# A change to a kernel

A Trainium2 kernel in raw Bass for eight cores. Each change is traced through the code before it is run; then its result is given, and at the end why.

## The inputs

From the reference program:

~~~python
kernel_name = 'mk_sandwich_d1_jaxref_2048_308333'
def setup_inputs(seed: int = 0):
    np.random.seed(seed)
    _w = jnp.asarray
    def _L0_attn_setup():
        import jax, jax.numpy as jnp
        import numpy as np
        B, S, DM = (2, 2048, 2048)
        H, KVH, HD = (16, 4, 128)
        REP = H // KVH
        ROPE_BASE = 10000.0
        EPS = 1e-06
        def _rope_tables(seq_len, dim):
            inv_freq = 1.0 / ROPE_BASE ** (jnp.arange(0, dim, 2, dtype=jnp.float32) / dim)
            t = jnp.arange(seq_len, dtype=jnp.float32)
            freqs = jnp.outer(t, inv_freq)
            emb = jnp.concatenate([freqs, freqs], -1)
            return (jnp.cos(emb), jnp.sin(emb))
        def _rotate_half(x):
            d = x.shape[-1] // 2
            return jnp.concatenate([-x[..., d:], x[..., :d]], axis=-1)
        key = jax.random.key(seed)
        k0, k1, k2, k3, k4 = jax.random.split(key, 5)
        w = lambda k, o, i: jax.random.normal(k, (o, i), jnp.float32) * (1.0 / np.sqrt(i))
        return {'x': jax.random.normal(k0, (B, S, DM), jnp.float32), 'Wq': w(k1, H * HD, DM), 'Wk': w(k2, KVH * HD, DM), 'Wv': w(k3, KVH * HD, DM), 'Wo': w(k4, DM, H * HD)}
    _L0_attn_in = _L0_attn_setup()
    def _L0_ffn_setup():
        import jax, jax.numpy as jnp
        import numpy as np
        EPS = 1e-08
        def _quantize(w):
            gamma = jnp.mean(jnp.abs(w))
            return jnp.clip(jnp.round(w / (gamma + EPS)), -1.0, 1.0)
        def _bitlinear(x, w):
            return jnp.matmul(x, _quantize(w).T)
        key = jax.random.key(seed)
        k1, k2, k3, k4 = jax.random.split(key, 4)
        d, h = (2048, 5632)
        x = jax.random.normal(k1, (4, 2048, d), dtype=jnp.float32)
        w1 = jax.random.normal(k2, (h, d), dtype=jnp.float32)
        w2 = jax.random.normal(k3, (h, d), dtype=jnp.float32)
        w3 = jax.random.normal(k4, (d, h), dtype=jnp.float32)
        return {'x': x, 'w1': w1, 'w2': w2, 'w3': w3}
    _L0_ffn_in = _L0_ffn_setup()
    _d = {
        "L0_attn_x": _L0_attn_in["x"],
        "L0_attn_Wq": _L0_attn_in["Wq"],
        "L0_attn_Wk": _L0_attn_in["Wk"],
        "L0_attn_Wv": _L0_attn_in["Wv"],
        "L0_attn_Wo": _L0_attn_in["Wo"],
        "L0_ffn_w1": _L0_ffn_in["w1"],
        "L0_ffn_w2": _L0_ffn_in["w2"],
        "L0_ffn_w3": _L0_ffn_in["w3"],
    }
    _x0 = _d["L0_attn_x"]
    _d["L0_attn_x"] = jax.random.normal(jax.random.fold_in(jax.random.key(seed), 1), (8, 2048, 2048), dtype=_x0.dtype)
    del _x0
    return _d
~~~

## The kernel

This version passes the check below. Parts that the changes do not touch are left out, as marked.

~~~python
import numpy as np
import ml_dtypes
from contextlib import ExitStack
import concourse.bass as bass
import concourse.mybir as mybir
from concourse.bass_utils import run_bass_kernel_spmd
from concourse.alu_op_type import AluOpType as OP
F32 = mybir.dt.float32
BF16 = mybir.dt.bfloat16
FP8 = mybir.dt.float8e4
AF = mybir.ActivationFunctionType
AXL = mybir.AxisListType
BF = ml_dtypes.bfloat16
S, D, HD = 2048, 2048, 128
NT = 16
HFF = 5632
NHC = HFF // 128
NW = HFF * D
# ... lines 19 to 24 stand in the diff
KF = 131072
VT = 147456
RING = 163840
WB = 180224
CS = 188416
TMP = 196608
FIX = 208896
W3Q = 65536
HIDO = 155648
QS = 188416
SB = 200704
SIG = 204800
HID0 = 163840
HID1 = 0
X1D = 24576
OD = 40960
class Pieces:
    def __init__(self):
        self.rows = []
        self.at = {}
# ... lines 45 to 51 stand in the diff
            self.at.setdefault(place, []).append(n)
            tot[eng] += 1
            self.cnt.append(dict(tot))
            if kind != "gam":
                self.cast[(kind, idx)] = tot[eng]
        def gamma(place, engs):
            for e in engs:
                k = next(gam, None)
                if k is not None:
                    put(place, e, "gam", k)
        for c in range(8):
            put(("x", 0), "A", "wv", c)
# ... lines 64 to 70 stand in the diff
            if 13 <= r < 17:
                strip = r - 13
            elif 29 <= r < 33:
                strip = 4 + r - 29
            elif 45 <= r < 49:
                strip = 8 + r - 45
            elif 56 <= r < 60:
                strip = 12 + r - 56
            if strip is not None:
                put(("u", r), "A", "wq", 2 * strip)
                put(("u", r), "A", "wq", 2 * strip + 1)
                gamma(("u", r), "D")
            elif r >= 68:
# ... lines 84 to 97 stand in the diff
PC = Pieces()
NPC = len(PC.rows)
NRA, NRD = PC.cnt[-1]["A"], PC.cnt[-1]["D"]
def q_unit(r):
    if r < 16:
        return r % 4, r // 4
# ... lines 104 to 122 stand in the diff
            sl = n % 2 if n < 4 else (n - 2) % 3
            seen[sl] += 1
            self.slot.append(sl)
            self.use.append(seen[sl])
            self.prev.append(last[sl])
            last[sl] = n
# ... lines 129 to 135 stand in the diff
def build_nc():
    nc = bass.Bass("TRN2", target_bir_lowering=False)
    def ext(name, shape, dt=F32):
        return nc.dram_tensor(name, shape, dt, kind="ExternalInput").ap()
    x0 = ext("x0", [S, D])
    wqk = ext("wqk", [20, 2, 128, 1024])
    wv = ext("wv", [8, 128, 1024])
    wo = ext("wo", [16, 2, 128, 1024])
    w1s = ext("w1s", [NHC, 128, 2048])
    w2s = ext("w2s", [NHC, 128, 2048])
    w3s = ext("w3s", [NHC, 128, 2048])
    cosd = ext("cosd", [128, S], BF16)
    sind = ext("sind", [128, S], BF16)
    cst = ext("cst", [128, 512], BF16)
    y = nc.dram_tensor("y", [S, D], F32, kind="ExternalOutput").ap()
    x1s = nc.dram_tensor("x1s", [S, D], F32, kind="Internal").ap()
    hids = nc.dram_tensor("hids", [8, 128, NHC, 256], BF16, kind="Internal").ap()
    with ExitStack() as ctx:
# ... lines 154 to 157 left out
        def sem(name):
            return ctx.enter_context(nc.semaphore(name))
        def f32(off, cols):
            return arena[:, off // 4:off // 4 + cols]
# ... lines 162 to 165 left out
        def bank(k, c0=0, n=512):
            t = psa if k < 4 else psb
            return t[:, 512 * (k % 4) + c0:512 * (k % 4) + c0 + n]
        def bank16(k):
            return bank(k).bitcast(BF16)
        def after(eng, s, n):
            if n > 0:
                eng.wait_ge(s, n)
# ... lines 174 to 192 left out
        gcol = f32(FIX + 1024, 220)
        onesf = f32(FIX + 1904, 128)
        stats = [f32(FIX + 2416 + 96 * n, 24) for n in range(2)]
        col = f32(FIX + 2608, 64)
        mv = [col[:, 2 * n:2 * n + 2] for n in range(2)]
        lnv = [col[:, 4 + n:5 + n] for n in range(2)]
        rstd = [col[:, 6 + n:7 + n] for n in range(2)]
        mv2, lnv2, rstd2 = col[:, 8:10], col[:, 10:11], col[:, 11:12]
        nmr = col[:, 12:13]
        eps_ln, eps_ln4, eps_at = col[:, 13:14], col[:, 14:15], col[:, 15:16]
        gsum = col[:, 16:19]
        thr = col[:, 20:26]
        wo_t = b16(XN, 16 * 2048).rearrange("p (c o) -> p c o", o=2048)
        ob = [f32(KF + 8192 * n, 2048) for n in range(2)]
        xr = [f32(VT + 8192 * n, 2048) for n in range(2)]
        cring = [f32(RING + 8192 * n, 2048) for n in range(3)]
# ... lines 209 to 214 stand in the diff
                b16(HID1, NHC * 256).rearrange("p (h t) -> p h t", t=256)]
        x1d = [f32(X1D + 8192 * n, 2048) for n in range(2)]
        od = [f32(OD + 8192 * n, 2048) for n in range(2)]
        def strip(g, h):
            if g == 3:
                return b16([WB, WB + 4096, KF, KF + 4096][h], 2048)
            return b16(49152 + 4096 * h, 2048)
        def unit_strip(r):
            return strip(None if r < 16 else (r - 16) // 16, r % 4)
        def qchunk(g, i):
            return q_all[:, 4 * g:4 * g + 4, 128 * i:128 * i + 128]
        def hv(ap):
            return ap.rearrange("p (h t) -> p h t", t=128)
        x_ld = [sem(f"x_ld{n}") for n in range(4)]
        c_ld = sem("cst_ld")
        cs_ld = sem("cossin_ld")
        r_ld = [sem(f"ring_ld{n}") for n in range(4)]
        r_act, r_dve = sem("ring_act"), sem("ring_dve")
        setup = sem("setup")
        a_bn, a_stat, a_ln, a_rstd = sem("a_bn"), sem("a_stat"), sem("a_ln"), sem("a_rstd")
        a_xn, a_tr, a_xnt = sem("a_xn"), sem("a_tr"), sem("a_xnt")
        a_pv, a_v = sem("a_pv"), sem("a_v")
        a_p, a_qb, a_cs, a_rot = sem("a_p"), sem("a_qb"), sem("a_cs"), sem("a_rot")
        a_exp, a_min, a_fin = sem("a_exp"), sem("a_min"), sem("a_fin")
        t_s, t_m, t_nd, t_ln, t_x = sem("t_s"), sem("t_m"), sem("t_nd"), sem("t_ln"), sem("t_x")
        t_o, t_sc, t_st = sem("t_o"), sem("t_sc"), sem("t_st")
        t_kt, t_ke = sem("t_kt"), sem("t_ke")
        xr_ld = [sem(f"xr_ld{n}") for n in range(2)]
        x1_st = [sem(f"x1_st{n}") for n in range(2)]
        b_u, b_cp, b_bn, b_st1, b_ln1 = sem("b_u"), sem("b_cp"), sem("b_bn"), sem("b_st1"), sem("b_ln1")
        b_r1, b_nm, b_xb, b_x1 = sem("b_r1"), sem("b_nm"), sem("b_xb"), sem("b_x1")
        b_bn2, b_st2, b_ln2, b_r2 = sem("b_bn2"), sem("b_st2"), sem("b_ln2"), sem("b_r2")
# ... lines 247 to 253 stand in the diff
        h_first = sem("hid_first")
        x1_ld = [sem(f"x1_ld{n}") for n in range(2)]
# ... lines 256 to 261 stand in the diff
        ND = [sum(parts(t) for t in range(k)) for k in range(NT + 1)]
        block = ctx.enter_context(nc.Block())
        @block.sync
        def _(sp):
            def load_piece(n):
                _, kind, k = PC.rows[n]
                if kind == "wv":
                    src = wv[k]
                elif kind == "wk":
                    src = wqk[k // 2, k % 2]
                elif kind == "wq":
                    src = wqk[4 + k // 2, k % 2]
                elif kind == "wo":
                    src = wo[k // 2, k % 2]
                else:
                    w = w1s if k < 88 else w2s
                    src = w[(k % 88) // 2, :, 1024 * (k % 2):1024 * (k % 2) + 1024]
                if n >= 4:
                    if PC.rows[n - 4][0] == "A":
                        sp.wait_ge(r_act, PC.cnt[n - 4]["A"])
                    else:
                        sp.wait_ge(r_dve, PC.cnt[n - 4]["D"])
                sp.dma_start(out=ring[n % 4], in_=src).then_inc(r_ld[n % 4], 16)
            def load_pieces(place):
                for n in PC.at.get(place, []):
                    load_piece(n)
            sp.dma_start(out=cst_t, in_=cst).then_inc(c_ld, 16)
            load_pieces(("x", 0))
            for i in range(1, NT):
                if i == 8:
                    sp.dma_start(out=cos_t, in_=cosd).then_inc(cs_ld, 16)
                if i == 9:
                    sp.dma_start(out=sin_t, in_=sind).then_inc(cs_ld, 16)
                load_pieces(("x", i))
            for r in range(NU):
                load_pieces(("u", r))
            for n in range(4):
                load_pieces(("t", n))
# ... lines 300 to 306 stand in the diff
                if p is None:
                    if SC.slot[n] < 2:
                        sp.wait_ge(r_act, NRA)
# ... lines 310 to 315 stand in the diff
                    sp.wait_ge(c_sgn, SC.signs[SC.rows[p]])
                sl = SC.slot[n]
                sp.dma_start(out=cring[sl], in_=src).then_inc(s_ld[sl], 16)
            for i in range(NT):
                load_pieces(("b", i))
            for n in range(len(SC.rows)):
                load_strip(n)
            def load_x1(t):
                if t < 2:
                    sp.wait_ge(c_u, len(UNITS))
                    sp.wait_ge(x1_st[t], 128)
                else:
                    sp.wait_ge(d_y, ND[t - 1])
                sp.dma_start(out=x1d[t % 2], in_=x1s[128 * t:128 * t + 128, :]).then_inc(x1_ld[t % 2], 16)
            sp.wait_ge(h_st[0], 16 * 20)
            sp.wait_ge(h_st[1], 16 * 20)
            sp.wait_ge(c_sgn, 2 * NHC + NHC)
            sp.dma_start(out=hbuf[0][:, 0:40], in_=hids[0, :, 0:40]).then_inc(h_first, 16)
            sp.wait_ge(h_st[0], 16 * 22)
            sp.wait_ge(h_st[1], 16 * 22)
            sp.dma_start(out=hbuf[0][:, 40:44], in_=hids[0, :, 40:44]).then_inc(h_ld[0], 16)
            load_x1(0)
            sp.dma_start(out=hbuf[1], in_=hids[1]).then_inc(h_ld[1], 16)
            load_x1(1)
            for t in range(2, NT):
                if t % 2 == 0 and t + 2 < NT:
                    sp.wait_ge(d_u, 4 * t)
                    sp.dma_start(out=hbuf[(t // 2 + 1) % 2], in_=hids[t // 2 + 1]).then_inc(
                        h_ld[(t // 2 + 1) % 2], 16)
                load_x1(t)
            sp.wait_ge(y_st[0], 16 * 8)
            sp.wait_ge(y_st[1], 16 * (7 + 4))
        @block.gpsimd
        def _(pool):
            for i in range(NT):
                after(pool, a_xn, i - 3)
# ... lines 352 to 355 left out
            for i in range(NT):
                pool.wait_ge(b_x1, i + 1)
                pool.dma_start(out=x1s[128 * i:128 * i + 128, :], in_=ob[i % 2]).then_inc(x1_st[i % 2], 16)
# ... lines 359 to 361 left out
            for hc in range(NHC):
                pool.wait_ge(c_hid, 4 * hc + 4)
                pool.dma_start(out=hids[:, :, hc, :].rearrange("a p t -> p a t"),
                               in_=hout[hc % 2].rearrange("p (a t) -> p a t", t=256)).then_inc(h_st[hc % 2], 16)
            for t in range(NT):
                n = D // parts(t)
# ... lines 368 to 372 left out
        def _(pe):
            def transposes(src, banks, s, first_wait):
                for half in range(2):
                    first_wait(half)
                    for k in range(8):
                        d = 8 * half + k
                        mm = pe.transpose(bank16(banks[half])[:, 128 * k:128 * k + 128],
                                          src[:, 128 * d:128 * d + 128], ident)
                    mm.then_inc(s, 1)
            def t1(i):
# ... lines 383 to 385 left out
                def banks_free(half):
                    after(pe, a_xnt, 2 * (i - 2) + half + 1)
                transposes(xnb[i % 2], (4, 5) if i % 2 == 0 else (6, 7), a_tr, banks_free)
            def v_unit(i):
                pe.wait_ge(a_xnt, 2 * i + 2)
                if i == 0:
                    pe.wait_ge(r_act, PC.cast[("wv", 7)])
                after(pe, a_v, i - 1)
                for d in range(16):
                    mm = pe.matmul(bank(i % 2), xn_all[:, i // 4, d, 128 * (i % 4):128 * (i % 4) + 128],
                                   wvb[:, 512 * d:512 * d + 512], start=(d == 0), stop=(d == 15))
                mm.then_inc(a_pv, 1)
# ... lines 398 to 402 left out
            def unit_mms(r, d0, d1):
                w = unit_strip(r)
                tb = q_unit(r)[1]
                for d in range(d0, d1):
                    mm = pe.matmul(bank(r % 2), w[:, 128 * d:128 * d + 128], xn_all[:, tb, d],
                                   start=(d == 0), stop=(d == 15))
                return mm
            def rot(r):
                pe.wait_ge(a_cs, r + 1)
                after(pe, a_fin, r)
                pe.matmul(bank(2), ident, qc, start=True, stop=False)
                pe.matmul(bank(2), perm, qs, start=False, stop=True).then_inc(a_rot, 1)
            def scores(j):
                g, i = j // 16, j % 16
                pe.wait_ge(a_fin, 16 + 16 * g + 4 * (i // 4) + 4)
                after(pe, t_m, j)
                pe.matmul(bank(3), kf_all[:, g, 128 * i:128 * i + 128], qchunk(g, i),
                          start=True, stop=True).then_inc(t_s, 1)
            def state(j):
# ... lines 422 to 428 left out
                pe.matmul(bank(6, 0, 128), kt, v_all[:, i, 128 * g:128 * g + 128],
                          start=(i == 0), stop=False, skip_group_check=True)
                pe.matmul(bank(6, 128, 128), kt, ones,
                          start=False, stop=False, skip_group_check=True).then_inc(t_sc, 1)
            def num_den(j):
                g, i = j // 16, j % 16
                pe.wait_ge(t_m, j + 1)
                after(pe, t_o, j)
                if i > 0:
                    pe.wait_ge(t_st, upd_count(j - 1))
                pe.matmul(bank(4), v_all[:, i, 128 * g:128 * g + 128], sm[j % 2],
                          start=True, stop=(i == 0))
                if i > 0:
                    pe.matmul(bank(4), st[(j - 1) % 2][:, 0:128], qchunk(g, i), start=False, stop=True)
                after(pe, t_x, j)
                mm = pe.matmul(bank(5), ones, sm[j % 2], start=True, stop=(i == 0))
                if i > 0:
                    mm = pe.matmul(bank(5), st[(j - 1) % 2][:, 128:256], qchunk(g, i),
                                   start=False, stop=True)
                mm.then_inc(t_nd, 1)
            def k_tokens(b):
                after(pe, t_ke, b)
                pe.wait_ge(a_fin, 16)
                for k in range(4):
                    i = 4 * (b % 4) + k
                    mm = pe.transpose(bank16(7)[:, 128 * k:128 * k + 128],
                                      kf_all[:, b // 4, 128 * i:128 * i + 128], ident)
                mm.then_inc(t_kt, 1)
            for r in range(NU):
                sidx, tb = q_unit(r)
                if r < 16:
                    pe.wait_ge(r_act, PC.cast[("wk", 2 * sidx + 1)])
                    pe.wait_ge(a_xnt, 8 * tb + 8)
                elif tb == 0:
                    pe.wait_ge(r_act, PC.cast[("wq", 2 * (sidx - 4) + 1)])
# ... lines 464 to 483 left out
            def wo_mm(i, oc, b, u):
                return pe.matmul(bank(BR[u % 6]), q_all[:, oc, 128 * i:128 * i + 128],
# ... lines 486 to 488 left out
            for n in range(7):
# ... lines 490 to 502 left out
                for oc in range(oc_next, oc_next + (4 if n == 6 else 2)):
                    pe.wait_ge(r_act, PC.cast[("wo", 2 * oc + 1)])
                    for b in ([0, 1, 3] if n == 0 else range(4)):
                        mm = wo_mm(0, oc, b, b)
                        if oc == 15:
                            mm.then_inc(b_u, 1)
                oc_next += 2
            def t2(i, banks):
                pe.wait_ge(b_xn, i + 1)
                def banks_free(half):
                    after(pe, b_xnt, 2 * (i - 1) + half + 1)
                transposes(xn2[i % 2], banks, b_tr, banks_free)
            xn2 = xnb
            for i in range(1, NT):
                if i == 1:
                    pe.wait_ge(t_o, 64)
                    pe.wait_ge(t_m, 64)
                for b in range(4):
                    u = 4 * i + b
                    after(pe, b_cp, u - 5)
                    for oc in range(16):
                        mm = wo_mm(i, oc, b, u)
                    mm.then_inc(b_u, 1)
                if i == 1:
                    pe.wait_ge(t_x, 64)
                    pe.wait_ge(t_st, 60)
# ... lines 529 to 565 stand in the diff
                return pe.matmul(bank(4 * (t % 2) + b), hbuf[(t // 2) % 2][:, hc, 128 * (t % 2):128 * (t % 2) + 128],
                                 w3q[:, hc, 512 * b:512 * b + 512], start=(hc == 0), stop=(hc == NHC - 1))
            for t in range(NT):
                if t == 0:
                    pe.wait_ge(c_sig, 4 * NHC)
                    pe.wait_ge(c_q, 3 * NHC)
                    pe.wait_ge(h_first, 16)
                    for hc in range(NHC):
                        if hc == 40:
                            pe.wait_ge(h_ld[0], 16)
                        for b in range(4):
                            mm = ffn2_mm(0, b, hc)
                            if hc == NHC - 1:
                                mm.then_inc(d_u, 1)
# ... lines 580 to 583 left out
                if t == 1:
                    pe.wait_ge(c_hid, 4 * NHC)
                for b in range(4):
                    after(pe, d_cp, 4 * (t - 2) + b + 1)
                    for hc in range(NHC):
                        mm = ffn2_mm(t, b, hc)
                    mm.then_inc(d_u, 1)
        @block.scalar
        def _(act):
            def use_pieces(place):
                for n in PC.of(place, "A"):
                    _, kind, k = PC.rows[n]
                    act.wait_ge(r_ld[n % 4], 16 * (n // 4 + 1))
                    src = ring[n % 4]
                    if kind == "gam":
                        act.activation(src, src, AF.Abs, accum_out=gcol[:, k:k + 1]).then_inc(r_act, 1)
                        continue
                    if kind == "wv":
                        dst = wvb[:, 1024 * k:1024 * k + 1024]
                    elif kind == "wk":
                        dst = strip(None, k // 2)[:, 1024 * (k % 2):1024 * (k % 2) + 1024]
                    elif kind == "wq":
# ... lines 606 to 608 left out
                        elif h < 2:
# ... lines 610 to 616 left out
                    act.copy(dst, src).then_inc(r_act, 1)
# ... lines 618 to 627 left out
            def copy_v(i):
                act.wait_ge(a_pv, i + 1)
                act.copy(v_all[:, i], bank(i % 2)).then_inc(a_v, 1)
# ... lines 631 to 642 left out
            def copy_qb(r):
                act.wait_ge(a_p, r + 1)
                after(act, a_cs, r - 1)
                act.copy(qb[r % 2], bank(r % 2)).then_inc(a_qb, 1)
            def exp_r(r):
                act.wait_ge(a_rot, r + 1)
                after(act, a_fin, r)
                act.activation(ex, bank(2), AF.Exp).then_inc(a_exp, 1)
            def recip(j):
                act.wait_ge(t_nd, j + 1)
                after(act, t_o, j)
                act.activation(rc, bank(5), AF.Ln, bias=eps_at).then_inc(t_ln, 1)
# ... lines 655 to 664 left out
            def copy_o(i, b):
                u = 4 * i + b
                act.wait_ge(b_u, u + 1)
                if b == 0:
                    if i < 2:
                        act.wait_ge(t_s, 64)
                    else:
                        act.wait_ge(x1_st[i % 2], 16 * (i // 2))
                        act.wait_ge(b_xn, i - 1)
                act.copy(ob[i % 2][:, 512 * b:512 * b + 512], bank(BR[u % 6])).then_inc(b_cp, 1)
# ... lines 675 to 683 left out
            def rstd_x1(i):
                act.wait_ge(b_st2, i + 1)
                act.activation(lnv2, mv2[:, 1:2], AF.Ln, bias=eps_ln4, scale=4.0).then_inc(b_ln2, 1)
                act.wait_ge(b_ln2, i + 1)
                act.activation(rstd2, lnv2, AF.Exp, scale=-0.5).then_inc(b_r2, 1)
            def evict2(i):
                for half in range(2):
                    act.wait_ge(b_tr, 2 * i + half + 1)
                    act.copy(q_all[:, 8 * half:8 * half + 8, 128 * i:128 * i + 128],
                             hv(bank16(((5, 6) if i < 15 else (3, 7))[half]))).then_inc(b_xnt, 1)
            def signs(row):
                kind, k = row
                n = SC.n[row]
                c = SC.signs[row]
# ... lines 698 to 713 stand in the diff
                after(act, c_q, c - 1)
                act.activation(sb, src, AF.Sign, bias=thr[:, 2 * w + 1:2 * w + 2]).then_inc(c_sgn, 1)
            for b in range(4):
                copy_o(0, b)
            use_pieces(("b", 0))
            for i in range(1, NT + 1):
                rstd_o(i - 1)
                if i >= 2:
                    evict2(i - 2)
                x_bias(i - 1)
                if i < NT:
                    copy_o(i, 0)
                    copy_o(i, 1)
                rstd_x1(i - 1)
                if i < NT:
                    copy_o(i, 2)
                    copy_o(i, 3)
                    use_pieces(("b", i))
                if i >= 14:
                    signs(("q", i - 14))
# ... lines 734 to 754 stand in the diff
                if b == 0:
                    after(act, y_st[t % 2], 16 * (t // 2))
                    if t < 2:
                        act.wait_ge(c_u, len(UNITS))
                act.copy(od[t % 2][:, 512 * b:512 * b + 512], bank(4 * (t % 2) + b)).then_inc(d_cp, 1)
            def rstd_d(t):
                act.wait_ge(d_st, t + 1)
                act.activation(lnv[0], mv[0][:, 1:2], AF.Ln, bias=eps_ln4).then_inc(d_ln, 1)
                act.wait_ge(d_ln, t + 1)
                act.activation(rstd[0], lnv[0], AF.Exp, scale=-0.5).then_inc(d_r, 1)
            def bias_d(t):
                act.wait_ge(d_nm, t + 1)
                act.wait_ge(x1_ld[t % 2], 16 * (t // 2 + 1))
                n = D // parts(t)
                for c in range(0, D, n):
# ... lines 770 to 781 left out
        def _(dve):
# ... lines 783 to 785 left out
            dve.memset(gcol, 0.0)
            dve.memset(onesf, 1.0).then_inc(setup, 1)
            def use_pieces(place):
                for n in PC.of(place, "D"):
                    k = PC.rows[n][2]
                    dve.wait_ge(r_ld[n % 4], 16 * (n // 4 + 1))
                    dve.reduce_sum(gcol[:, k:k + 1], ring[n % 4], axis=AXL.X,
                                   apply_absolute_value=True).then_inc(r_dve, 1)
            def bn(src, st_, b, s):
                return dve.bn_stats(st_[:, 6 * b:6 * b + 6], src[:, 512 * b:512 * b + 512]).then_inc(s, 1)
# ... lines 796 to 801 left out
            def norm1(i):
                dve.wait_ge(a_rstd, i + 1)
                after(dve, a_tr, 2 * (i - 1))
                dve.tensor_scalar(xnb[i % 2], xb[i % 4], mv[i % 2][:, 0:1], rstd[i % 2],
                                  OP.subtract, OP.mult).then_inc(a_xn, 1)
# ... lines 807 to 812 left out
            def cos_sin(r):
                tb = q_unit(r)[1]
# ... lines 815 to 817 left out
                after(dve, a_rot, r)
                dve.tensor_tensor(qc, qb[r % 2], cos_t[:, 512 * tb:512 * tb + 512], OP.mult)
                dve.tensor_tensor(qs, qb[r % 2], sin_t[:, 512 * tb:512 * tb + 512], OP.mult).then_inc(a_cs, 1)
            def clip(r):
                dve.wait_ge(a_exp, r + 1)
                dve.tensor_scalar(ex, ex, 1.0, None, OP.min).then_inc(a_min, 1)
            def elu1(r):
                sidx, tb = q_unit(r)
                dst = (kf_all[:, sidx] if sidx < 4 else q_all[:, sidx - 4])[:, 512 * tb:512 * tb + 512]
                dve.wait_ge(a_min, r + 1)
                dve.scalar_tensor_tensor(dst, bank(2), 1.0, ex, OP.add, OP.max).then_inc(a_fin, 1)
            def masked(j):
                dve.wait_ge(t_s, j + 1)
                after(dve, t_nd, j - 1)
                dve.tensor_tensor(hv(sm[j % 2]), hv(bank(3)),
                                  mask[:, None, :].to_broadcast([128, 4, 128]), OP.mult).then_inc(t_m, 1)
            def state_copy(j):
# ... lines 835 to 837 left out
                after(dve, t_nd, j)
                dve.tensor_copy(st[j % 2], bank(6, 0, 256)).then_inc(t_st, 1)
            def attn_out(j):
                dve.wait_ge(t_x, j + 1)
                dve.tensor_tensor(qchunk(j // 16, j % 16), hv(bank(4)), hv(rc), OP.mult).then_inc(t_o, 1)
            def k_tokens(b):
                dve.wait_ge(t_kt, b + 1)
                after(dve, t_sc, upd_count(4 * b - 5) if b >= 2 else 0)
# ... lines 846 to 864 left out
            def stat_o(i, b):
                dve.wait_ge(b_cp, 4 * i + b + 1)
                bn(ob[i % 2], stats[0], b, b_bn)
            def aggr_o(i):
                dve.wait_ge(b_bn, 4 * i + 4)
                dve.bn_aggr(mv[0], stats[0]).then_inc(b_st1, 1)
            def neg_mean(i):
                dve.wait_ge(b_r1, i + 1)
                dve.tensor_scalar(nmr, mv[0][:, 0:1], rstd[0], -1.0, OP.mult, OP.mult).then_inc(b_nm, 1)
            def x1_tile(i):
                dve.wait_ge(b_xb, i + 1)
                dve.scalar_tensor_tensor(ob[i % 2], ob[i % 2], rstd[0], xr[i % 2],
                                         OP.mult, OP.add).then_inc(b_x1, 1)
                dve.wait_ge(b_x1, i + 1)
                for b in range(4):
# ... lines 880 to 885 stand in the diff
                    dve.wait_ge(b_tr, 2 * (i - 1))
                else:
                    dve.wait_ge(a_p, NU)
                dve.tensor_scalar(xnb[i % 2], ob[i % 2], mv2[:, 0:1], rstd2,
                                  OP.subtract, OP.mult).then_inc(b_xn, 1)
            for b in range(3):
                stat_o(0, b)
            use_pieces(("b", 0))
            for i in range(1, NT + 1):
                stat_o(i - 1, 3)
                aggr_o(i - 1)
                neg_mean(i - 1)
                x1_tile(i - 1)
                if i < NT:
                    stat_o(i, 0)
                    stat_o(i, 1)
                norm2(i - 1)
                if i < NT:
# ... lines 904 to 921 stand in the diff
                    dve.tensor_tensor(qst[s % 3], qst[s % 3], sb, OP.add).then_inc(c_q, 1)
            def add_signs(row):
                dve.wait_ge(c_sgn, SC.signs[row])
                dst = qst[row[1] % 3] if row[0] == "q" else w3q[:, row[1]]
# ... lines 926 to 962 stand in the diff
                bn(od[t % 2], stats[0], b, d_bn)
            def finish(t):
                dve.wait_ge(d_bn, 4 * t + 4)
                dve.bn_aggr(mv[0], stats[0]).then_inc(d_st, 1)
                dve.wait_ge(d_r, t + 1)
                dve.tensor_scalar(nmr, mv[0][:, 0:1], rstd[0], -1.0, OP.mult, OP.mult).then_inc(d_nm, 1)
                n = D // parts(t)
                for k in range(parts(t)):
                    dve.wait_ge(d_xb, ND[t] + k + 1)
                    dve.scalar_tensor_tensor(od[t % 2][:, n * k:n * k + n], od[t % 2][:, n * k:n * k + n],
                                             rstd[0], x1d[t % 2][:, n * k:n * k + n],
                                             OP.mult, OP.add).then_inc(d_y, 1)
            for t in range(NT):
                for b in range(4):
# ... lines 977 to 979 left out
def _host_pack(Wq, Wk, Wv, Wo, w1, w2, w3):
# ... lines 981 to 987 left out
    w1p = np.ascontiguousarray(
        f(w1).reshape(NHC, 128, 16, 128).transpose(0, 3, 2, 1)).reshape(NHC, 128, 2048)
    w2p = np.ascontiguousarray(
        f(w2).reshape(NHC, 128, 16, 128).transpose(0, 3, 2, 1)).reshape(NHC, 128, 2048)
    w3p = np.ascontiguousarray(f(w3).reshape(D, NHC, 128).transpose(1, 2, 0))
# ... lines 993 to 1007 left out
def kernel(L0_attn_x, L0_attn_Wq, L0_attn_Wk, L0_attn_Wv, L0_attn_Wo,
# ... lines 1009 to 1014 left out
    shared = dict(wqk=wqk, wv=wvp, wo=wop, w1s=w1p, w2s=w2p, w3s=w3p, cosd=cos, sind=sin, cst=cst)
    in_maps = [dict(x0=np.ascontiguousarray(x[c]), **shared) for c in range(8)]
    res = run_bass_kernel_spmd(nc, in_maps, core_ids=list(range(8)))
    return np.stack([np.asarray(r["y"], np.float32) for r in res.results], 0)
~~~

## The check

Each version is built for the chip and then run in the instruction-level simulator with its race detector on. The run must end, and the outputs must be finite and agree with the reference within bounds. A version can fail by a data race, a semaphore race, a deadlock, NaN or inf, wrong values, a read of memory that it has not written, or a refusal by the build. The simulator fills memory that was never written with NaN and refuses most reads of bytes that still belong to an earlier tile.

## Change 1, to the kernel above

~~~diff
--- before.py
+++ after.py
@@ -19,6 +19,8 @@
 EPS_LN, EPS_ATT, EPS_Q = 1e-5, 1e-6, 1e-8
 NU = 80
 LAG = 22
+NA = 10
+NW2A = 28
 ARENA_F32 = 52984
 Q0 = 0
 XN = 65536
@@ -45,7 +47,7 @@
         self.cnt = []
         self.cast = {}
         tot = {"A": 0, "D": 0}
-        gam = iter(range(176))
+        gam = iter(range(88 + 2 * NW2A))
         def put(place, eng, kind, idx):
             n = len(self.rows)
             self.rows.append((eng, kind, idx))
@@ -64,7 +66,7 @@
         for i in range(1, NT):
             if 4 <= i < 12:
                 put(("x", i), "A", "wk", i - 4)
-            if i >= 6:
+            if i >= 8:
                 gamma(("x", i), "A")
         for r in range(NU):
             strip = None
@@ -84,14 +86,14 @@
                 put(("u", r), "A", "wo", 2 * (r - 68))
                 put(("u", r), "A", "wo", 2 * (r - 68) + 1)
             elif r >= LAG and r % 2:
-                gamma(("u", r), "ADA")
+                gamma(("u", r), "A")
             else:
                 gamma(("u", r), "AD")
         for n in range(4):
             put(("t", n), "A", "wo", 24 + 2 * n)
             put(("t", n), "A", "wo", 25 + 2 * n)
         for i in range(NT):
-            gamma(("b", i), "ADA")
+            gamma(("b", i), "ADA" if i % 2 == 0 else "AD")
         assert next(gam, None) is None
     def of(self, place, eng):
         return [n for n in self.at.get(place, []) if self.rows[n][0] == eng]
@@ -104,19 +106,35 @@
     return 4 + 4 * ((r - 16) // 16) + r % 4, (r // 4) % 4
 def upd_count(j):
     return 15 * (j // 16) + min(j % 16 + 1, 15)
-UNITS = [(0, 0), (0, 1), (0, 2), (1, 0), (1, 1), (1, 2), (0, 3), (1, 3)]
-for _s in range(2, 2 * NHC):
+SEQ = ([2 * h for h in range(NA)] + [2 * h + 1 for h in range(NA)] + list(range(2 * NA, 2 * NHC)))
+POS = {s: p for p, s in enumerate(SEQ)}
+UNITS = [(0, 0), (0, 1), (0, 2), (2, 0), (2, 1), (2, 2), (0, 3), (2, 3)]
+for _s in SEQ[2:]:
     UNITS += [(_s, _t) for _t in range(4)]
 UIDX = {u: n for n, u in enumerate(UNITS)}
-G3_AT = {h: [k for k in range(3 * h, 3 * h + 3) if k < NHC] for h in range(15)}
-Q3_AT = {16 + h: [2 * h, 2 * h + 1] for h in range(22)}
+GATES = [(s // 2, t) for s, t in UNITS if s % 2 == 0]
+GIDX = {g: n for n, g in enumerate(GATES)}
+def unit_bank(s, tb):
+    return 4 * ((s // 2 if s // 2 < NA else s) % 2) + tb
+PREV_USER = {}
+_last = {}
+for _u in UNITS:
+    PREV_USER[_u] = _last.get(unit_bank(*_u))
+    _last[unit_bank(*_u)] = _u
+NG2 = NHC - NW2A
+G2_AT = {p: [NW2A + 2 * p, NW2A + 2 * p + 1] for p in range(NG2 // 2)}
+G3_AT = {p: [k for k in range(3 * (p - 10) // 2, 3 * (p - 9) // 2) if k < NHC] for p in range(10, 40)}
+P_G2, P_G3 = 8, 40
+Q3_AT = {p: [p - 42] for p in range(42, 42 + NHC)}
 class Strips:
     def __init__(self):
         self.rows = [("q", 0), ("q", 1), ("q", 2), ("q", 3)]
-        for h in range(NHC):
-            self.rows += [("g", k) for k in G3_AT.get(h, [])]
-            self.rows += [("w", k) for k in Q3_AT.get(h, [])]
-            self.rows += [("q", 2 * h + 4 + k) for k in range(2) if h + 2 < NHC]
+        for p in range(2 * NHC):
+            self.rows += [("h", k) for k in G2_AT.get(p, [])]
+            self.rows += [("g", k) for k in G3_AT.get(p, [])]
+            self.rows += [("w", k) for k in Q3_AT.get(p + 1, [])]
+            if p + 4 < 2 * NHC:
+                self.rows.append(("q", p + 4))
         self.slot, self.use, self.prev = [], [], []
         seen, last = [0, 0, 0], [None, None, None]
         for n in range(len(self.rows)):
@@ -129,7 +147,7 @@
         self.n = {row: n for n, row in enumerate(self.rows)}
         self.signs, c = {}, 0
         for row in self.rows:
-            if row[0] != "g":
+            if row[0] in "qw":
                 c += 1
                 self.signs[row] = c
 SC = Strips()
@@ -209,6 +227,7 @@
         qst = [b16(QS + 4096 * n, 2048) for n in range(3)]
         sb = b16(SB, 2048)
         sig = [f32(SIG + 2048 * n, 512) for n in range(2)]
+        gate = [f32(W3Q + 8192 * n, 2048) for n in range(NA)]
         hout = [b16(HIDO + 4096 * n, 2048) for n in range(2)]
         w3q = f8(W3Q, NHC * 2048).rearrange("p (h o) -> p h o", o=2048)
         hbuf = [b16(HID0, NHC * 256).rearrange("p (h t) -> p h t", t=256),
@@ -247,7 +266,7 @@
         b_xn, b_tr, b_xnt = sem("b_xn"), sem("b_tr"), sem("b_xnt")
         g_sum, g_mm, g_thr = sem("g_sum"), sem("g_mm"), sem("g_thr")
         s_ld = [sem(f"strip_ld{n}") for n in range(3)]
-        c_sgn, c_q, c_g3 = sem("c_sgn"), sem("c_q"), sem("c_g3")
+        c_sgn, c_q, c_g2, c_g3 = sem("c_sgn"), sem("c_q"), sem("c_g2"), sem("c_g3")
         c_u, c_sig, c_hid = sem("c_u"), sem("c_sig"), sem("c_hid")
         h_st = [sem(f"hid_st{n}") for n in range(2)]
         h_ld = [sem(f"hid_ld{n}") for n in range(2)]
@@ -256,6 +275,10 @@
         d_u, d_cp, d_bn, d_st, d_ln = sem("d_u"), sem("d_cp"), sem("d_bn"), sem("d_st"), sem("d_ln")
         d_r, d_nm, d_xb, d_y = sem("d_r"), sem("d_nm"), sem("d_xb"), sem("d_y")
         y_st = [sem(f"y_st{n}") for n in range(2)]
+        def gate_tile(hc, tb):
+            if hc < NA:
+                return gate[hc][:, 512 * tb:512 * tb + 512]
+            return sig[(4 * hc + tb) % 2]
         BR = [0, 1, 2, 7, 3, 4]
         def parts(t):
             return 4 if t == NT - 1 else 1
@@ -300,7 +323,9 @@
             def load_strip(n):
                 kind, k = SC.rows[n]
                 if kind == "q":
-                    src = (w1s if k % 2 == 0 else w2s)[k // 2]
+                    src = (w1s if SEQ[k] % 2 == 0 else w2s)[SEQ[k] // 2]
+                elif kind == "h":
+                    src = w2s[k]
                 else:
                     src = w3s[k]
                 p = SC.prev[n]
@@ -310,6 +335,8 @@
                         sp.wait_ge(r_dve, NRD)
                     else:
                         sp.wait_ge(b_tr, 32)
+                elif SC.rows[p][0] == "h":
+                    sp.wait_ge(c_g2, SC.rows[p][1] - NW2A + 1)
                 elif SC.rows[p][0] == "g":
                     sp.wait_ge(c_g3, SC.rows[p][1] + 1)
                 else:
@@ -529,37 +556,43 @@
                 if i == 13:
                     pe.wait_ge(b_xnt, 24)
                     pe.wait_ge(g_sum, 1)
-                    pe.matmul(bank(5, 0, 2), onesf, gsum[:, 0:2], start=True, stop=True).then_inc(g_mm, 1)
+                    pe.matmul(bank(5, 0, 1), onesf, gsum[:, 0:1], start=True, stop=True).then_inc(g_mm, 1)
                     pe.wait_ge(g_thr, 1)
                 t2(i - 1, (5, 6))
             for s, tb in UNITS:
-                hc, k = s // 2, s % 2
-                if (s, tb) == (1, 1):
+                p = POS[s]
+                if (s, tb) == (2, 1):
                     t2(15, (3, 7))
                 if (s, tb) == (0, 0):
                     pe.wait_ge(b_xnt, 24)
-                if (s, tb) == (1, 1):
+                if (s, tb) == (2, 1):
                     pe.wait_ge(b_xnt, 30)
                 if (s, tb) == (0, 3):
                     pe.wait_ge(b_xnt, 32)
-                if s == 0:
-                    if tb < 3:
-                        pe.wait_ge(b_cp, 61 + tb)
+                if s == 0 and tb < 3:
+                    pe.wait_ge(b_cp, 61 + tb)
                 if tb == 0:
-                    pe.wait_ge(c_q, SC.signs[("q", s)])
-                if hc >= 1:
-                    if k == 0:
-                        pe.wait_ge(c_sig, 4 * (hc - 1) + tb + 1)
+                    pe.wait_ge(c_q, SC.signs[("q", p)])
+                prev = PREV_USER[(s, tb)]
+                if prev is not None:
+                    if prev[0] % 2 == 0:
+                        pe.wait_ge(c_sig, GIDX[(prev[0] // 2, tb)] + 1)
                     else:
-                        pe.wait_ge(c_hid, 4 * (hc - 1) + tb + 1)
-                if hc == 15 and k == 0 and tb == 2:
-                    pe.wait_ge(c_hid, 4 * (hc - 1) + 1)
+                        pe.wait_ge(c_hid, 4 * (prev[0] // 2) + tb + 1)
+                if p == P_G2 and tb == 2:
+                    pe.wait_ge(c_sig, GIDX[(p - 1, 0)] + 1)
                     pe.wait_ge(g_sum, 2)
+                    pe.matmul(bank(4, 0, 1), onesf, gsum[:, 1:2], start=True, stop=True).then_inc(g_mm, 1)
+                if p == P_G2 + 1 and tb == 0:
+                    pe.wait_ge(g_thr, 2)
+                if p == P_G3 and tb == 2:
+                    pe.wait_ge(c_hid, 4 * (p // 2 - 1) + 1)
+                    pe.wait_ge(g_sum, 3)
                     pe.matmul(bank(4, 0, 1), onesf, gsum[:, 2:3], start=True, stop=True).then_inc(g_mm, 1)
-                if hc == 15 and k == 1 and tb == 0:
-                    pe.wait_ge(g_thr, 2)
+                if p == P_G3 + 1 and tb == 0:
+                    pe.wait_ge(g_thr, 3)
                 for d in range(16):
-                    mm = pe.matmul(bank(4 * k + tb), qst[s % 3][:, 128 * d:128 * d + 128],
+                    mm = pe.matmul(bank(unit_bank(s, tb)), qst[p % 3][:, 128 * d:128 * d + 128],
                                    q_all[:, d, 512 * tb:512 * tb + 512], start=(d == 0), stop=(d == 15))
                 mm.then_inc(c_u, 1)
             def ffn2_mm(t, b, hc):
@@ -698,16 +731,19 @@
                 act.wait_ge(s_ld[SC.slot[n]], 16 * SC.use[n])
                 src = cring[SC.slot[n]]
                 if kind == "q":
-                    w = k % 2
+                    w = SEQ[k] % 2
                     if k == 0:
                         act.wait_ge(g_thr, 1)
+                    if k == NA:
+                        act.wait_ge(g_thr, 2)
                     if k >= 3:
-                        act.wait_ge(c_u, max(UIDX[(k - 3, t)] for t in range(4)) + 1)
+                        act.wait_ge(c_u, max(UIDX[(SEQ[k - 3], t)] for t in range(4)) + 1)
                     dst = qst[k % 3]
                 else:
                     w = 2
                     if k == 0:
-                        act.wait_ge(g_thr, 2)
+                        act.wait_ge(g_thr, 3)
+                        act.wait_ge(c_hid, 4 * NA)
                     dst = w3q[:, k]
                 act.activation(dst, src, AF.Sign, bias=thr[:, 2 * w:2 * w + 1],
                                saturate=False if kind == "w" else None)
@@ -734,21 +770,27 @@
             def sigmoid(hc, tb):
                 n = 4 * hc + tb
                 act.wait_ge(c_u, UIDX[(2 * hc, tb)] + 1)
-                after(act, c_hid, n - 1)
-                act.activation(sig[n % 2], bank(tb), AF.Sigmoid).then_inc(c_sig, 1)
+                if hc >= NA:
+                    act.wait_ge(c_hid, n - 1)
+                if (hc, tb) in ((8, 0), (9, 0)):
+                    act.wait_ge(x1_st[hc - 8], 128)
+                act.activation(gate_tile(hc, tb), bank(unit_bank(2 * hc, tb)), AF.Sigmoid).then_inc(c_sig, 1)
+            for tb in range(3):
+                sigmoid(0, tb)
             evict2(15)
-            for hc in range(NHC):
-                for tb in range(2):
-                    sigmoid(hc, tb)
-                if hc == 0:
-                    signs(("q", 3))
-                else:
-                    for k in range(2):
-                        if hc + 1 < NHC:
-                            signs(("q", 2 * hc + 2 + k))
-                for tb in range(2, 4):
-                    sigmoid(hc, tb)
-                for k in Q3_AT.get(hc, []):
+            for hc, tb in GATES[3:8]:
+                sigmoid(hc, tb)
+            for p in range(1, 2 * NHC):
+                gate_here = p >= 2 and SEQ[p] % 2 == 0
+                if gate_here:
+                    sigmoid(SEQ[p] // 2, 0)
+                    sigmoid(SEQ[p] // 2, 1)
+                if p + 2 < 2 * NHC:
+                    signs(("q", p + 2))
+                if gate_here:
+                    sigmoid(SEQ[p] // 2, 2)
+                    sigmoid(SEQ[p] // 2, 3)
+                for k in Q3_AT.get(p, []):
                     signs(("w", k))
             def copy_d(t, b):
                 act.wait_ge(d_u, 4 * t + b + 1)
@@ -880,6 +922,12 @@
                     bn(ob[i % 2], stats[1], b, b_bn2)
                 dve.wait_ge(b_bn2, 4 * i + 4)
                 dve.bn_aggr(mv2, stats[1]).then_inc(b_st2, 1)
+            def threshold(w, bk, n):
+                dve.wait_ge(g_mm, n)
+                dve.tensor_scalar(thr[:, 2 * w:2 * w + 1], bank(bk, 0, 1), 0.5 / NW, 0.5 * EPS_Q,
+                                  OP.mult, OP.add)
+                dve.tensor_scalar(thr[:, 2 * w + 1:2 * w + 2], bank(bk, 0, 1), -0.5 / NW, -0.5 * EPS_Q,
+                                  OP.mult, OP.add).then_inc(g_thr, 1)
             def norm2(i):
                 dve.wait_ge(b_r2, i + 1)
                 if i >= 2:
@@ -904,18 +952,12 @@
                     stat_o(i, 2)
                     use_pieces(("b", i))
                 if i == 12:
-                    dve.wait_ge(r_act, NRA)
-                    dve.wait_ge(r_dve, NRD)
-                    dve.reduce_sum(gsum[:, 0:1], gcol[:, 0:88], axis=AXL.X)
-                    dve.reduce_sum(gsum[:, 1:2], gcol[:, 88:176], axis=AXL.X).then_inc(g_sum, 1)
+                    last = max(n for n in range(NPC) if PC.rows[n][1:] == ("gam", 87))
+                    dve.wait_ge(r_act, PC.cnt[last]["A"])
+                    dve.wait_ge(r_dve, PC.cnt[last]["D"])
+                    dve.reduce_sum(gsum[:, 0:1], gcol[:, 0:88], axis=AXL.X).then_inc(g_sum, 1)
                 if i == 13:
-                    dve.wait_ge(g_mm, 1)
-                    for w in range(2):
-                        for sgn in range(2):
-                            f = 0.5 - sgn
-                            ins = dve.tensor_scalar(thr[:, 2 * w + sgn:2 * w + sgn + 1], bank(5, w, 1),
-                                                    f / NW, f * EPS_Q, OP.mult, OP.add)
-                    ins.then_inc(g_thr, 1)
+                    threshold(0, 5, 1)
                 if i >= 14:
                     s = i - 14
                     dve.wait_ge(c_sgn, SC.signs[("q", s)])
@@ -926,37 +968,44 @@
                 dve.tensor_tensor(dst, dst, sb, OP.add,
                                   saturate=None if row[0] == "q" else False).then_inc(c_q, 1)
             def hidden(hc, tb):
-                n = 4 * hc + tb
                 dve.wait_ge(c_u, UIDX[(2 * hc + 1, tb)] + 1)
-                dve.wait_ge(c_sig, n + 1)
+                dve.wait_ge(c_sig, GIDX[(hc, tb)] + 1)
                 if tb == 0:
                     after(dve, h_st[hc % 2], 16 * (hc // 2))
-                dve.tensor_tensor(hout[hc % 2][:, 512 * tb:512 * tb + 512], bank(4 + tb), sig[n % 2],
-                                  OP.mult).then_inc(c_hid, 1)
-            for hc in range(NHC):
-                hidden(hc, 0)
-                hidden(hc, 1)
-                if hc == 0:
-                    add_signs(("q", 3))
-                else:
-                    for k in range(2):
-                        if hc + 1 < NHC:
-                            add_signs(("q", 2 * hc + 2 + k))
-                hidden(hc, 2)
-                hidden(hc, 3)
-                for k in G3_AT.get(hc, []):
-                    n = SC.n[("g", k)]
-                    dve.wait_ge(s_ld[SC.slot[n]], 16 * SC.use[n])
-                    dve.reduce_sum(gcol[:, 176 + k:177 + k], cring[SC.slot[n]], axis=AXL.X,
-                                   apply_absolute_value=True).then_inc(c_g3, 1)
-                if hc == 14:
+                dve.tensor_tensor(hout[hc % 2][:, 512 * tb:512 * tb + 512], bank(unit_bank(2 * hc + 1, tb)),
+                                  gate_tile(hc, tb), OP.mult).then_inc(c_hid, 1)
+            def abs_sum(row, c, done):
+                n = SC.n[row]
+                dve.wait_ge(s_ld[SC.slot[n]], 16 * SC.use[n])
+                dve.reduce_sum(gcol[:, c:c + 1], cring[SC.slot[n]], axis=AXL.X,
+                               apply_absolute_value=True).then_inc(done, 1)
+            for p in range(2 * NHC):
+                hc, value = SEQ[p] // 2, SEQ[p] % 2 == 1
+                if value:
+                    hidden(hc, 0)
+                    hidden(hc, 1)
+                if p >= 1 and p + 2 < 2 * NHC:
+                    add_signs(("q", p + 2))
+                if value:
+                    hidden(hc, 2)
+                    hidden(hc, 3)
+                for k in G2_AT.get(p, []):
+                    abs_sum(("h", k), 88 + 2 * NW2A + k - NW2A, c_g2)
+                for k in G3_AT.get(p, []):
+                    abs_sum(("g", k), 176 + k, c_g3)
+                if p == P_G2 - 1:
+                    dve.wait_ge(r_act, NRA)
+                    dve.wait_ge(r_dve, NRD)
+                    dve.wait_ge(c_g2, NG2)
+                    dve.reduce_sum(gsum[:, 1:2], gcol[:, 88:176], axis=AXL.X).then_inc(g_sum, 1)
+                if p == P_G2:
+                    threshold(1, 4, 2)
+                if p == P_G3 - 1:
                     dve.wait_ge(c_g3, NHC)
                     dve.reduce_sum(gsum[:, 2:3], gcol[:, 176:220], axis=AXL.X).then_inc(g_sum, 1)
-                    dve.wait_ge(g_mm, 2)
-                    dve.tensor_scalar(thr[:, 4:5], bank(4, 0, 1), 0.5 / NW, 0.5 * EPS_Q, OP.mult, OP.add)
-                    dve.tensor_scalar(thr[:, 5:6], bank(4, 0, 1), -0.5 / NW, -0.5 * EPS_Q,
-                                      OP.mult, OP.add).then_inc(g_thr, 1)
-                for k in Q3_AT.get(hc, []):
+                if p == P_G3:
+                    threshold(2, 4, 3)
+                for k in Q3_AT.get(p, []):
                     add_signs(("w", k))
             def stat_d(t, b):
                 dve.wait_ge(d_cp, 4 * t + b + 1)
~~~

### Trace

1. The hunks, in order.
- Constants `NA = 10`, `NW2A = 28`.
- The gamma iterator shrinks to 88 + 56 = 144 pieces, and three placements thin out.
- `SEQ`, `POS`, `UNITS`, `GIDX`, `unit_bank`, `PREV_USER`, `G2_AT`, `G3_AT`, `P_G2 = 8`, `P_G3 = 40` and `Q3_AT` are new or redefined; `Strips` gains rows of kind "h".
- Signs are counted for "q" and "w" rows only.
- Buffer `gate`: ten fp32 tiles of 8192 bytes at W3Q; semaphore `c_g2`; helper `gate_tile`.
- Sync: the source of "q" follows `SEQ`, "h" loads w2 strips, a slot last used by "h" waits on `c_g2`.
- PE: threshold matmuls split three ways (bank 5 at i == 13, bank 4 at p = 8 and p = 40); waits by `PREV_USER`.
- ACT `signs`: waits `g_thr` 1, 2 and 3 at k = 0, k = NA and w row 0. The sigmoid loop is reordered.
- DVE: `threshold`, `abs_sum`, and a new loop over p.

2. Does the piece count reach 144? Loop x gives i = 8..15, 8 pieces. Loop u has 16 strip units at one piece each, 12 units r >= 68 with none, 17 odd non-strip units from 23 to 67 with "A", and 35 others with "AD": 16 + 17 + 70 = 103. That makes 111. Loop b offers 8*3 + 8*2 = 40, so 151 are offered against 144, and `assert next(gam, None) is None` holds. Column 87 falls inside loop u, well before the i == 12 sum.

3. Are columns 88 to 175 whole? Pieces 88..143 cover w2 strips 0..27 in halves. `abs_sum(("h", k), 88 + 2 * NW2A + k - NW2A, c_g2)` puts k = 28 in column 144 and k = 43 in 159. Columns 160..175 stay at `dve.memset(gcol, 0.0)`. The sum is complete.

4. Gate tiles: 65536 + 10*8192 = 147456. Tiles 0..7 lie on `wo_t` (65536..131072), tiles 8 and 9 on `ob[0]` and `ob[1]` at KF. PE reads `wo_t` before it starts UNITS, and the Trainium skill states that matmuls complete in program order, so the `c_u` wait of sigmoid orders the overwrite. For `ob`, `act.wait_ge(x1_st[hc - 8], 128)` covers eight stores of 16 each; the DVE reads of `ob` by `norm2` precede the transposes that PE waited for. W rows reuse the bytes after `act.wait_ge(c_hid, 4 * NA)`, when all ten gates are consumed. No conflict.

5. Strip ring. Rows n = 0..3 are q0..q3 in slots 0, 1, 0, 1. For p = 0..7, n = 4 + 3p is an "h" in slot 2, n = 5 + 3p an "h" in slot 0, n = 6 + 3p is q(p+4) in slot 1. At p = 0: h28 (n = 4) is the first use of slot 2, h29 (n = 5) follows q2 and waits c_sgn 3, q4 (n = 6) follows q3 and waits c_sgn 4. At p = 7: h42 (n = 25) follows h40, h43 (n = 26) follows h41, and q11 (n = 27) follows q10. From p = 1 on, the h loads wait on `c_g2`, which DVE raises at the p before. The sixteen h sums can finish by p = 7.

6. First trips of the new order. UNITS begins (0,0), (0,1), (0,2), (2,0), then `t2(15, (3, 7))` before (2,1). ACT runs `sigmoid(0, 0..2)`, `evict2(15)`, then GATES[3:8] = (1,0), (1,1), (1,2), (0,3), (1,3), matching PE's order. At p = 1 ACT issues signs q3, which waits for c_u 7 (unit (0,3) at index 6); DVE issues add_signs q3. PE at p = 2 needs q2, already added at i = 16. These progress.

7. The p = 8 threshold on PE. Position 8 is s = 16, hc 8, banks 0..3. At tb == 2 PE waits `c_sig` for gate (7, 0), which frees bank 4 (hc 7 uses banks 4..7), and `g_sum` 2, then writes bank 4 and raises g_mm to 2. `g_sum` 2 comes from DVE at p == 7 after `dve.wait_ge(c_g2, NG2)`. PE reaches p = 8 with q8, which DVE adds at p = 6. So g_mm reaches 2.

8. Who raises g_thr to 2, and when? DVE, at `if p == P_G2: threshold(1, 4, 2)`, that is in trip p = 8. In the loop body this line stands after `if p >= 1 and p + 2 < 2 * NHC: add_signs(("q", p + 2))`. At p = 8 that call is `add_signs(("q", 10))`. Does its wait need g_thr 2?

9. `add_signs` opens with `dve.wait_ge(c_sgn, SC.signs[row])`. No "w" row precedes q10: the first is added when Q3_AT.get(p + 1) is nonempty, at p = 41. So signs[("q", 10)] = 11. Only `signs` increments `c_sgn`, once per call: q0, q1, q2 in the i loop (i = 14, 15, 16), then q3 at p = 1 up to q9 at p = 7, which makes 10. The eleventh is ACT's `signs(("q", 10))` at p = 8.

10. In that call k = 10 = NA, so `if k == NA: act.wait_ge(g_thr, 2)` stands before both Sign activations. SEQ[10] = 1, the first value strip, so w = 1 needs w2's threshold. ACT waits for DVE's threshold(1); DVE waits first for ACT's c_sgn 11. The raw program's DVE stream has its wait ahead of the threshold instructions, and the Trainium skill states that the VectorE queue is strict FIFO. Could g_thr reach 2 otherwise? Its increments are in `threshold` only: threshold(0, 5, 1) gives 1, threshold(1, 4, 2) gives 2. No other source. The cycle is closed.

11. Do the rest follow it? PE completes p = 8, stops at p = 9 tb 0 on `pe.wait_ge(g_thr, 2)`, and sync stops at q11 on c_sgn 11. Nothing breaks the cycle. By contrast the third threshold at p = 40 precedes the first w row at p = 42 in ACT and DVE, so that one is ordered.

12. Other places. PREV_USER for s = 1 (p = 10, banks 0..3) names s = 16 and waits on its `c_sig`; from p = 20 on, banks alternate by s % 2 and prior users are found in the same way. The `hidden` sigmoid guard `act.wait_ge(c_hid, n - 1)` applies for hc >= 10. No earlier fault shows.

13. Weighing: nothing before p = 8 fails, and the circular wait between DVE's add_signs q10 and ACT's g_thr 2 wait holds on every schedule. The forecast is a deadlock in the FFN's first phase, met before any output tile is stored.

Verdict before the run: it deadlocks (chance of passing: 3 in 100).

### Result

The version deadlocked.

~~~text
DeadlockException: Deadlock detected!
simulate(): machine quiescent with 5 timeline(s) still parked — deadlock:
  Core 0: DVE waits for ACT, ACT waits for DVE.
  Core 0: DVE is stuck at I-19882 (EventSemaphore, just before kernel.py:968): c_sgn (Sem165) is 10 and must be >= 11. ACT I-16716 (Activation, kernel.py:751) would add 1, but comes 4 instructions after I-16712, where ACT is stuck; 121 more instructions would add to it.
  Core 0: ACT is stuck at I-16712 (EventSemaphore, just before kernel.py:748): g_thr (Sem161) is 1 and must be >= 2. DVE I-19886 (TensorScalarPtr, kernel.py:929) would add 1, but comes 4 instructions after I-19882, where DVE is stuck; 1 more instruction would add to it.
  Core 0: PE is stuck at I-6516 (EventSemaphore, just before kernel.py:595): g_thr (Sem161) is 1 and must be >= 2. DVE I-19886 (TensorScalarPtr, kernel.py:929) would add 1, but comes 4 instructions after I-19882, where DVE is stuck; 1 more instruction would add to it.
  Core 0: SP is stuck at I-549 (EventSemaphore, just before kernel.py:345): c_sgn (Sem165) is 10 and must be >= 11. ACT I-16716 (Activation, kernel.py:751) would add 1, but comes 4 instructions after I-16712, where ACT is stuck; 121 more instructions would add to it.
  Core 0: PL is stuck at I-1014 (EventSemaphore, just before kernel.py:391): c_hid (Sem171) is 0 and must be >= 4. DVE I-19891 (TensorTensor, kernel.py:975) would add 1, but comes 9 instructions after I-19882, where DVE is stuck; 175 more instructions would add to it.
~~~

## Trying a fix

Steps 8 to 10 found it: DVE needs `c_sgn` 11 (it is 10), ACT needs `g_thr` 2 (it is 1). The threshold must precede `add_signs(("q", 10))`. From p = 42, ACT's even trips hold a like cycle: `sigmoid(21, 2)` needs `c_hid` 85 from DVE's p = 43, but `signs(("w", 0))` follows it.

~~~diff
--- before.py
+++ after.py
@@ -788,9 +788,9 @@
                 if p + 2 < 2 * NHC:
                     signs(("q", p + 2))
+                for k in Q3_AT.get(p, []):
+                    signs(("w", k))
                 if gate_here:
                     sigmoid(SEQ[p] // 2, 2)
                     sigmoid(SEQ[p] // 2, 3)
-                for k in Q3_AT.get(p, []):
-                    signs(("w", k))
             def copy_d(t, b):
                 act.wait_ge(d_u, 4 * t + b + 1)
@@ -999,5 +999,5 @@
                     dve.wait_ge(c_g2, NG2)
                     dve.reduce_sum(gsum[:, 1:2], gcol[:, 88:176], axis=AXL.X).then_inc(g_sum, 1)
-                if p == P_G2:
+                if p == P_G2 - 1:
                     threshold(1, 4, 2)
                 if p == P_G3 - 1:
~~~

At the end of p = 7 DVE needs only `g_mm` 2; PE gives it with q8, added at p = 6, `c_sig` for gate (7, 0) and `g_sum` 2. In even trips the w signs now precede the sigmoids that need DVE's next trip, and row order is kept, so `c_sgn` and `c_q` still reach 132. The risk is a race or a cycle after p = 8, which the run never reached; the printed counts show none. Chance of passing: 88 in 100.

The patched version passed the check.

The patched version passed, not run on a chip. The threshold hunk cures the cycle that the first run showed: nothing else stands in DVE's stream between the end of trip 7 and `add_signs(("q", 10))`. The w hunk cures the cycle read from the code at p = 42; no run tested it alone. It gives up starting sigmoids 2 and 3 before the w signs. Those sigmoids could perhaps move to the next trip instead.

## Why change 1 failed

The rule comes from code and message: each engine executes its own stream in order, so a wait holds back whatever stands behind it, including the increment that another engine needs first. Both cycles follow from it; the one in the w rows is read from the code, since no run reached it. Before change 1 the w2 threshold was computed at i == 13, together with w1's, before any sign of w2, and both sigmoids and `hidden` of one hc ran in the same trip. A chip would hang too: the debugging page of the Trainium skill names unsatisfiable semaphore waits as a cause.

The trace in hindsight. Steps 8 to 10 decided it. Step 10 is wrong where it says "No other source": `threshold(2, 4, 3)` also increments `g_thr`, at p = 40. It lies behind the same parked DVE wait, so the conclusion stands, and the message's "1 more instruction would add to it" fits. The first run confirms step 11's parking places for PE and SP. It says nothing of the p = 40 threshold or of the w rows written over the gate tiles, which it did not reach; the patched version has both and passed. The trace missed the second cycle at p = 42: step 11 rightly orders the p = 40 threshold before the first w row, and step 12 names the `c_hid` guard of the sigmoids, but neither follows that guard into the w row's own wait.

To carry over. When a change moves a producer (here a threshold) later in one engine's loop, check whether that engine waits anywhere ahead of the producer, in the same trip or an earlier one, for work another engine does only after the producer's count. Check the same for a producer that stays in place when a wait is put ahead of it, as at p = 42.
